# A change to a kernel

A Trainium2 kernel in raw Bass. Each change is traced through the code before it is run; then its result is given, and at the end why.

## The inputs

From the reference program:

~~~python
kernel_name = 'mk_gnn_preln_d1_gnn_r32_a49891'
_drawn_inputs = setup_inputs
def setup_inputs(seed: int=0):
    np.random.seed(seed)
    _w = jnp.asarray
    def _rec_inputs():
        import jax
        import jax.numpy as jnp
        _gk = jax.random.key(seed)
        x = -0.0006008 + 1.001 * jax.random.normal(jax.random.fold_in(_gk, 1), (3125, 256), jnp.float32)
        src = jax.random.randint(jax.random.fold_in(_gk, 2), (50000,), 0, 3125, jnp.int32)
        dst = jnp.minimum((3125 * jax.random.uniform(jax.random.fold_in(_gk, 3), (50000,)) ** 2.0).astype(jnp.int32), 99999)
        _o = jnp.argsort(dst, stable=True)
        src = src[_o]
        dst = dst[_o]
        return (x, src, dst)
    x, src, dst = _rec_inputs()
    def _L0_gnn_setup():
        import jax, jax.numpy as jnp
        import numpy as np
        N_NODES = 10000
        N_EDGES = 10000
        IN_CH = 256
        LATENT = 128
        OUT_CH = 256
        def _glorot(key, fan_in, fan_out):
            s = jnp.sqrt(2.0 / (fan_in + fan_out)).astype(jnp.float32)
            return jax.random.normal(key, (fan_in, fan_out), dtype=jnp.float32) * s
        def _sage_conv(x, src, dst, Wl, Wr, b):
            n = x.shape[0]
            agg = jax.ops.segment_sum(x[src], dst, num_segments=n)
            deg = jax.ops.segment_sum(jnp.ones_like(dst, dtype=x.dtype), dst, num_segments=n)
            mean = agg / jnp.maximum(deg, 1.0)[:, None]
            return mean @ Wl + x @ Wr + b
        key = jax.random.key(seed)
        ks = jax.random.split(key, 16)
        x = jax.random.normal(ks[0], (N_NODES, IN_CH), dtype=jnp.float32)
        edge_index = jax.random.randint(ks[1], (2, N_EDGES), 0, N_NODES, dtype=jnp.int64)
        dims = [(IN_CH, 2 * LATENT), (2 * LATENT, LATENT), (LATENT, 2 * LATENT), (2 * LATENT, OUT_CH)]
        params = {}
        for i, (fi, fo) in enumerate(dims, start=1):
            params[f'Wl{i}'] = _glorot(ks[2 + 3 * (i - 1)], fi, fo)
            params[f'Wr{i}'] = _glorot(ks[3 + 3 * (i - 1)], fi, fo)
            params[f'b{i}'] = jnp.zeros((fo,), dtype=jnp.float32)
        return {'x': x, 'edge_index': edge_index, **params}
    _L0_gnn_all = _L0_gnn_setup()
    _L0_gnn_in = {k: v for k, v in _L0_gnn_all.items() if k in ('Wl1', 'Wr1', 'b1', 'Wl2', 'Wr2', 'b2', 'Wl3', 'Wr3', 'b3', 'Wl4', 'Wr4', 'b4')}
    del _L0_gnn_all
    return {'x': x, 'src': src, 'dst': dst, 'L0_gnn_Wl1': _L0_gnn_in['Wl1'], 'L0_gnn_Wr1': _L0_gnn_in['Wr1'], 'L0_gnn_b1': _L0_gnn_in['b1'], 'L0_gnn_Wl2': _L0_gnn_in['Wl2'], 'L0_gnn_Wr2': _L0_gnn_in['Wr2'], 'L0_gnn_b2': _L0_gnn_in['b2'], 'L0_gnn_Wl3': _L0_gnn_in['Wl3'], 'L0_gnn_Wr3': _L0_gnn_in['Wr3'], 'L0_gnn_b3': _L0_gnn_in['b3'], 'L0_gnn_Wl4': _L0_gnn_in['Wl4'], 'L0_gnn_Wr4': _L0_gnn_in['Wr4'], 'L0_gnn_b4': _L0_gnn_in['b4']}
def setup_inputs(seed=0):
    import zlib
    import numpy as np
    out = dict(_drawn_inputs(seed))
    spreads = {'L0_gnn_b1': (0.0, 0.1),
     'L0_gnn_b2': (0.0, 0.1),
     'L0_gnn_b3': (0.0, 0.1),
     'L0_gnn_b4': (0.0, 0.1)}
    factors = {}
    for name, (base, spread) in spreads.items():
        noise = np.random.default_rng([zlib.crc32(name.encode()), seed]).standard_normal(out[name].shape)
        drawn = base * np.exp(spread * noise) if base else spread * noise
        out[name] = jnp.asarray(drawn.astype(out[name].dtype))
    for name, factor in factors.items():
        out[name] = (out[name] * factor).astype(out[name].dtype)
    return out
~~~

## The kernel

This version passes the check below. Parts that the changes do not touch are left out, as marked.

~~~python
import concourse.bass as bass
from concourse import mybir
from contextlib import ExitStack, contextmanager
class Order:
    def __init__(self, engine, semaphore):
        self.engine, self.semaphore, self.count, self.before = engine, semaphore, 0, 0
    def after(self, instruction):
        instruction.then_inc(self.semaphore, 1)
        self.count += 1
        self.engine.wait_ge(self.semaphore, self.before + self.count)
    @contextmanager
    def rounds(self, done_rounds, per_round, n_rounds):
        start = self.count
        self.before, self.count = done_rounds * per_round + start, 0
        yield
        assert self.count == per_round, (self.count, per_round)
        self.before, self.count = 0, start + per_round * n_rounds
def sage_stack_kernel(nc, x, src, dst, Wl1, Wr1, b1, Wl2, Wr2, b2, Wl3, Wr3, b3, Wl4, Wr4, b4, out):
    f32, f16, bf16, i32 = mybir.dt.float32, mybir.dt.float16, mybir.dt.bfloat16, mybir.dt.int32
    ALU, ACT, AX = mybir.AluOpType, mybir.ActivationFunctionType, mybir.AxisListType
    P = 128
    N, D = x.shape
    E = src.shape[0]
    F2 = Wl2.shape[1]
    NT = -(-N // P)
    TAIL = N - (NT - 1) * P
    TPC = 4
    CH = TPC * P
    NFULL = (NT - 1) // TPC
    NCH = NFULL + 1
    assert NFULL * TPC == NT - 1 and 0 < TAIL <= P
    ET = -(-E // P)
    EG = -(-ET // P)
    WIN = 8
    PAIRS = -(-N // (2 * WIN))
    NWIN = 2 * PAIRS
    WPC = CH // WIN
    WTAIL = NWIN - NFULL * WPC
    KEYS = WIN * NT
    NPAD = NWIN * WIN
    PAD_DST = NPAD - 1
    assert PAD_DST >= N
    WCOLS = 4
    WP = NWIN // WCOLS
    assert WP * WCOLS == NWIN and WP <= P
    RING = 4
    GROUPS = 3
    BATCH = 4
    STEPS = ([20, 11, 9, 8, 7, 6, 6, 6] + [5] * 8 + [4] * 8 + [3] * 96 + [2] * NWIN)[:NWIN]
    def pairs_of(c):
        return list(range(c * WPC // 2, min((c + 1) * WPC // 2, PAIRS)))
    def steps_of(pairs):
        return sum(STEPS[2 * w] + STEPS[2 * w + 1] for w in pairs)
    ORDER = [NFULL - 1, NFULL] + list(range(NFULL - 2, -1, -1))
    assert NCH % 2 == 1 and NCH >= 5
    DUE = {-1: ORDER[0:1], 0: ORDER[1:3], **{q: [ORDER[q + 1]] for q in range(2, NCH - 2)}}
    FILLS = {q: [w for c in DUE.get(q, []) for w in pairs_of(c)] for q in range(-1, NCH)}
    spread = pairs_of(ORDER[-1])
    even = sum(steps_of(FILLS[q] + spread * (q == 0)) for q in range(0, NCH)) / (NCH - 2)
    for q in [0] + list(range(2, NCH - 2)):
        more = []
        while steps_of(FILLS[q] + more + spread[-1:]) <= even:
            more.insert(0, spread.pop())
        FILLS[q] += more
    FILLS[NCH - 2] = spread
    DUE[NCH - 2] = [ORDER[-1]]
    FILL = [w for q in range(-1, NCH) for w in FILLS[q]]
    FILL_AT = {w: i for i, w in enumerate(FILL)}
    HOT_AT = {w: steps_of(FILL[:FILL_AT[w]]) for w in FILL}
    NSTEPS = -(-sum(STEPS) // RING) * RING
    assert KEYS <= 256 and P <= KEYS
    assert NSTEPS <= 1024
    RUNS = []
    for w in (2 * pair + half for pair in FILL for half in range(2)):
        at = HOT_AT[w // 2] + STEPS[w - 1] * (w % 2)
        if not RUNS or RUNS[-1][2] != STEPS[w] or RUNS[-1][0] + RUNS[-1][1] != w:
            RUNS.append([w, 0, STEPS[w], at])
        RUNS[-1][1] += 1
    AHEAD = 2
    def script(q):
        steps = [("step", (w, i)) for w in FILLS[q] for i in range(steps_of([w]))]
        events, taken = [], 0
        for k in range(NT):
            for half, kind in enumerate(("sum", "half")):
                events.append((kind, k))
                upto = min(len(steps), -(-len(steps) * (2 * k + half + 1) // (2 * (NT - AHEAD))))
                events += steps[taken:upto]
                taken = upto
        return events + [("summed", NT - 1)]
    def filled_after(q):
        return sum(len(FILLS[p]) for p in range(-1, q + 1))
    def hots_after(q):
        return steps_of(FILL[:filled_after(q)])
    TCOLS = (ET + max(STEPS) + BATCH + 1) // 2 * 2
    H0_SCALE = 2048.0
    FP16_ROOM = 32768.0
    EPS = 1e-5
    FAR = 1024.0
    ctx = ExitStack()
    with ctx:
        def sb(name, shape, dt):
            return ctx.enter_context(nc.sbuf_tensor(name, shape, dt))
        def pb(name, shape, dt):
            return ctx.enter_context(nc.psum_tensor(name, shape, dt))
        def sem(name):
            return ctx.enter_context(nc.semaphore(name))
        counts = sb("counts", [P, NT, NPAD], f16)
        H = sb("H", [P, NT, 2, D], f16)
# ... lines 109 to 114 left out
        hot_src = part[0].rearrange("p (g n r) -> p g n r", g=GROUPS, r=RING)
        hot_key = part[1].rearrange("p (g n r) -> p g n r", g=GROUPS, r=RING)
# ... lines 117 to 127 left out
        aggT = sb("aggT", [P, 2, CH], f32)
        selfT = sb("selfT", [P, 2, CH], f32)
        newT = sb("newT", [P, 2, CH], f32)
# ... lines 131 to 136 left out
        scale = columns[:, 5:8]
# ... lines 138 to 143 left out
        rdeg_columns = uppers[:, 2 * NCH * TPC:3 * NCH * TPC].rearrange("p (q t) -> p q t", t=TPC)
        ident32 = uppers[:, 3 * NCH * TPC:3 * NCH * TPC + P]
        heavy_key = uppers[:, 3 * NCH * TPC + P:]
        rstd, shift = norm_parts[:, 0, :, :], norm_parts[:, 1, :, :]
        def region(first, last, rows_):
            return taker([[k, first // 2, last // 2] for k in rows_])
        def taker(room):
            def take(*shape):
                size = 1
                for n in shape:
                    size *= n
                r = next(r for r in room if r[1] + size <= r[2])
                at = counts[:, r[0], :].bitcast(f32)[:, r[1]:r[1] + size]
                r[1] += size
                if len(shape) == 2:
                    at = at.rearrange("p (a b) -> p a b", a=shape[0])
                if len(shape) == 3:
                    at = at.rearrange("p (a b c) -> p a b c", a=shape[0], b=shape[1])
                return at
            return take
        XROWS = NCH
# ... lines 165 to 220 left out
        window_ps = pb("window_ps", [P, 2, 512], f32)
        degree_ps = pb("degree_ps", [P, 512], f32)
        agg_ps = pb("agg_ps", [P, 2, 512], f32)
        lin_ps = pb("lin_ps", [P, 2, 512], f32)
        turn_ps = pb("turn_ps", [P, 2 * TPC, P], f16)
        rdeg_d = nc.dram_tensor("rdeg_d", [1, NCH * CH], f32, kind="Internal").ap()
        hT_d = [nc.dram_tensor(f"hT{i}_d", [P, 2, NCH * CH], f32, kind="Internal").ap() for i in range(4)]
        H_d = [None] + [nc.dram_tensor(f"H{i}_d", [P, NT, 2 * w], f16, kind="Internal").ap()
# ... lines 229 to 280 left out
        rdeg_stored = sem("rdeg_stored")
        hT_stored = [sem(f"hT{i}_stored") for i in range(4)]
        L = range(5)
        self_loaded = [sem(f"self_loaded_{i}") for i in L]
# ... lines 285 to 296 left out
        H_loaded = [sem(f"H_loaded_{i}") for i in range(NCH)]
        x4_loaded = sem("x4_loaded")
        x4_biased = sem("x4_biased")
        out_made = sem("out_made")
        out_stored = sem("out_stored")
        AGG = [0, 2, 1, 1, 2]
        SELF = [0, 2, 2, 1, 2]
        NEW = [0, 2, 1, 2, 2]
        TURNS = [0, 1, 1, 2, 0]
        LIN = [0, 2, 1, 2, 2]
        NW = 12
        CONSTS_TURN, CONSTS_RANGE = 1, 7
        CONSTS_STEPS = CONSTS_RANGE + 3 * len(RUNS) + 2
        CONSTS = CONSTS_STEPS + 8
        LATE = 16 * 6
        x4 = newH[:, :, :, :].rearrange("p t h f -> p (t h f)").bitcast(f32).rearrange("p (t f) -> p t f", t=TPC)
        FULL = (CH, TPC)
        LAST = (TAIL, 1)
        def newH_flat(width):
            return newH[:, :, :, :].rearrange("p t h f -> p (t h f)")[:, 0:TPC * width].rearrange(
                "p (t w) -> p t w", t=TPC)
        def chunk_at(q):
            return ORDER[q] if isinstance(q, int) else q * -1 + NFULL
        def size_of(c):
            return LAST if isinstance(c, int) and c == NFULL else FULL
        def both(q, full, last):
            return full * q - (full - last if not isinstance(q, int) or q > 1 else 0)
        def over_places(eng, do):
            do(1, 1)
            do(2, 0)
            with eng.Fori(1, NCH // 2) as i:
                do(2 * i + 1, 1)
                do(2 * i + 2, 0)
        def chunk_cols(c, n):
            return bass.ds(c * CH, n)
        REST_AT = {1: (0, 4, 9), 2: (0, 8), 3: (0, 7, 11)}
        DEGREE_TURN_K, DEGREE_COPY_K = 12, 13
        LIN_K, NARROW_K, TURN_K = 2, 10, 18
        RELU_K, HIGH_K = 4, 12
        LOW_K, DEGREE_K, COPY_K = 14, 0, 20
        SLOTS = len(FILLS[-1]) // (NCH - 1)
        assert SLOTS >= 5
        block = ctx.enter_context(nc.Block())
        @block.sync
        def _(sp):
            full = E // P // P * P
            more = E // P - full
            rest = E - (full + more) * P
            for rows_, edges, loaded in ((dst_rows, dst, dst_loaded), (src_rows, src, src_loaded)):
                sp.dma_start(rows_[:, 0:full // P, :],
                             edges[0:full * P].rearrange("(g p e) -> p g e", p=P, e=P)).then_inc(loaded, 16)
                sp.wait_ge(pads_set, 2)
                sp.dma_start(rows_[0:more, full // P, :],
                             edges[full * P:(full + more) * P].rearrange("(p e) -> p e", e=P)
                             ).then_inc(loaded, 16)
                sp.dma_start(rows_[more:more + 1, full // P, 0:rest],
                             edges[(full + more) * P:E].rearrange("(p e) -> p e", p=1)).then_inc(loaded, 16)
            def load_x(c):
                n, t = size_of(c)
                if n == CH:
                    sp.dma_start(x_in[c], x_chunk(c)).then_inc(x_loaded[c], 16)
                else:
                    sp.wait_ge(tail_cleared, 1)
                    sp.dma_start(x_in[c][0:n, 0, :], x[c * CH:N, :]).then_inc(x_loaded[c], 16)
            def x_chunk(c):
                return x[chunk_cols(c, CH), :].rearrange("(t p) f -> p t f", p=P)
            def store_h0T(c):
                n, t = size_of(c)
                sp.wait_ge(h0T_copied, 2 * (c + 1))
                sp.dma_start(hT_d[0][:, :, chunk_cols(c, n)], newT[:, :, 0:n]).then_inc(hT_stored[0], 16)
            for c in range(NCH):
                load_x(c)
            nw = 0
            def small(dst_ap, src_ap, scattered=False):
                nonlocal nw
                nw += 1
                sp.dma_start(dst_ap, src_ap, allow_slow_non_contiguous=scattered).then_inc(weights_loaded, 16)
            for i, w in enumerate((Wl1, Wr1)):
                small(W14[:, i, :, :], w.rearrange("(k p) n -> p k n", p=P))
            for i, w in enumerate((Wl2, Wr2)):
                small((Wl2_sb[:, :, :], Wr2s)[i], w.rearrange("(k p) n -> p k n", p=P))
            for i, w in enumerate((Wl3, Wr3)):
                small(W3s[i], w)
            small(bT[:, 0:2], b1.rearrange("(k p) -> p k", p=P), True)
            small(bT[:, 2:3], b2.rearrange("(k p) -> p k", p=P), True)
            small(bT[:, 3:5], b3.rearrange("(k p) -> p k", p=P), True)
            for i, b in enumerate((b1, b2, b3)):
                small(bias_rows[i][:, 0:b.shape[0]],
                      b.rearrange("(o n) -> o n", o=1).broadcast_to([P, b.shape[0]]))
            assert nw == NW
            for c in range(NCH):
                store_h0T(c)
            for l in (1, 2, 3, 4):
                sp.wait_ge(hT_stored[l - 1], 16 * NCH)
                def load_self(q):
                    c = chunk_at(q)
                    n, t = size_of(c)
                    sp.dma_start(selfT[:, 0:SELF[l], 0:n], hT_d[l - 1][:, 0:SELF[l], chunk_cols(c, n)]
                                 ).then_inc(self_loaded[l], 16)
                def load_rdeg(q):
                    c = chunk_at(q)
                    n, t = size_of(c)
                    sp.dma_start(rdeg[:, 0:n], rdeg_d[0:1, chunk_cols(c, n)].broadcast_to([P, n])
                                 ).then_inc(rdeg_loaded[l], 16)
                def store_rdeg(q):
                    c = ORDER[q]
                    n, t = size_of(c)
                    rows_ = P if n == CH else n
                    sp.dma_start(rdeg_d[0, c * CH:c * CH + n].rearrange("(t p) -> p t", p=rows_),
                                 rdeg_columns[0:rows_, q, 0:t], allow_slow_non_contiguous=True
                                 ).then_inc(rdeg_stored, 16)
                def store_new(q):
                    c = chunk_at(q)
                    n, t = size_of(c)
                    sp.wait_ge(relu_done[l], NEW[l] * (q + 1))
                    sp.dma_start(hT_d[l][:, 0:NEW[l], chunk_cols(c, n)], newT[:, 0:NEW[l], 0:n]
                                 ).then_inc(hT_stored[l], 16)
                def store_H(q):
                    c = chunk_at(q)
                    n, t = size_of(c)
                    sp.wait_ge(turn_copied[l], TURNS[l] * (q + 1))
                    sp.dma_start(H_d[l][:, bass.ds(c * TPC, t), :], newH_flat(2 * F2 * TURNS[l])[:, 0:t, :]
                                 ).then_inc(H_stored[l], 16)
                def store_out(q):
                    c = chunk_at(q)
                    n, t = size_of(c)
                    sp.wait_ge(out_made, both(q + 1, 2, 1))
                    o = newT[:, :, :].rearrange("p a b -> p (a b)").rearrange("p (t f) -> p t f", t=TPC)
                    if n == CH:
                        sp.dma_start(out[chunk_cols(c, CH), :].rearrange("(t p) f -> p t f", p=P), o
                                     ).then_inc(out_stored, 16)
                    else:
                        sp.dma_start(out[c * CH:N, :], o[0:n, 0, :]).then_inc(out_stored, 16)
                def load_x4(q):
                    c = chunk_at(q)
                    n, t = size_of(c)
                    if n == CH:
                        sp.dma_start(x4[:, :, :], x_chunk(c)).then_inc(x4_loaded, 16)
                    else:
                        sp.dma_start(x4[0:n, 0, :], x[c * CH:N, :]).then_inc(x4_loaded, 16)
                def after(q, last=False):
                    sp.wait_ge(lin_done[l], both(q + 1, LIN[l], 1 if l == 4 else LIN[l]))
                    if not last:
# ... lines 440 to 489 left out
        def _(pool):
# ... lines 491 to 499 left out
            def numbers(ap, pattern, base=0, rows=0):
                nonlocal made
                made += 1
                nc.gpsimd.iota(ap, pattern=pattern, base=base, channel_multiplier=rows,
                               allow_small_or_imprecise_dtypes=True).then_inc(consts_made, 1)
            def fill(ap, value):
                nonlocal made
                made += 1
                nc.gpsimd.memset(ap, value).then_inc(consts_made, 1)
# ... lines 509 to 532 left out
            made += 1
            nc.gpsimd.tensor_copy(ident16[:, :], ident32[:, :]).then_inc(consts_made, 1)
            assert made == CONSTS, (made, CONSTS)
            for c in range(NCH):
# ... lines 537 to 542 left out
            def bias_x(q):
                n, t = size_of(chunk_at(q))
                pool.wait_ge(x4_loaded, 16 * (q + 1))
                for i in range(t):
                    q = P if n == CH else n
                    nc.gpsimd.tensor_tensor(x4[0:q, i, :], x4[0:q, i, :], b4rows[0:q, :], ALU.add
                                            ).then_inc(x4_biased, 1)
            bias_x(0)
            bias_x(1)
            with pool.Fori(2, NCH) as q:
                bias_x(q)
        def heavy_group(q):
            return (hots_after(q) // RING + 1) % GROUPS
        def heavy_registers(eng, name):
            return ([eng.alloc_register(f"{name}_plan{i}") for i in range(2)],
                    [eng.alloc_register(f"{name}_heavy{c}") for c in range(NCH)])
        def load_heavy(eng, regs):
            eng.wait_ge(plan_made, 3)
            eng.load(regs[1], heavy[0:1, :])
        def heavy_windows(eng, c, regs, do):
            n_heavy = eng.snap(regs[1][c], min_val=0, max_val=WPC)
            with eng.If(n_heavy > 0):
                with eng.Fori(0, n_heavy) as i:
                    w = (c * WPC + i).with_bounds(min_val=0, max_val=NWIN - 1)
                    eng.load(regs[0], plan[0:1, bass.ds(w, 1), :])
                    do(w, eng.snap(regs[0][0], min_val=0, max_val=ET + max(STEPS)),
                       eng.snap(regs[0][1], min_val=1, max_val=ET))
        @block.vector
        def _(dve):
# ... lines 572 to 585 left out
            def h0_moments(c):
                n, t = size_of(c)
                dve.wait_ge(x_loaded[c], 16)
                if c > 0:
                    dve.wait_ge(moments_made, TPC * c)
                for i in range(t):
                    order.after(v.bn_stats(stats[:, i, :], x_in[c][:, i, :])) if i == t - 1 else v.bn_stats(
                        stats[:, i, :], x_in[c][:, i, :])
                for i in range(t):
                    v.bn_aggr(moments[c][:, i, :], stats[:, i, :]).then_inc(moments_made, 1)
            def h0_shift(c):
                n, t = size_of(c)
                dve.wait_ge(root_made, c + 1)
                order.after(v.reciprocal(rstd[:, c, 0:t], rstd[:, c, 0:t]))
                v.scalar_tensor_tensor(out=shift[:, c, 0:t], in0=moments[c][:, 0:t, 0], scalar=-1.0,
                                       in1=rstd[:, c, 0:t], op0=ALU.mult, op1=ALU.mult).then_inc(shift_made, 1)
# ... lines 602 to 622 left out
            dve.wait_ge(ranges_turned, 1)
            v.tensor_copy(lo_row, degree_ps[:, 0:NWIN]).then_inc(lo_copied, 1)
            dve.wait_ge(lo_copied, 1)
            dve.wait_ge(consts_made, CONSTS_STEPS)
# ... lines 627 to 635 left out
            dve.wait_ge(edges_turned, 2)
            v.tensor_copy(edge_key, window_ps[:, 0, 0:TCOLS]).then_inc(edge_tables, 1)
            v.tensor_copy(edge_src, window_ps[:, 1, 0:TCOLS]).then_inc(edge_tables, 1)
            h0_shift(0)
            h0_moments(1)
# ... lines 641 to 672 left out
            def row_norm(into, row):
                order.after(v.tensor_tensor(sq_row[:, 0:row.shape[-1]], row, row, ALU.mult))
                v.tensor_reduce(out=into, in_=sq_row[:, 0:row.shape[-1]], axis=AX.X, op=ALU.add
                                ).then_inc(rows_summed, 1)
            def with_bias(width, i):
                order.after(v.scalar_tensor_tensor(out=bound_b[:, 0:width], in0=bias_rows[i][:, 0:width], scalar=-1.0,
                                                   in1=bias_rows[i][:, 0:width], op0=ALU.mult, op1=ALU.max))
                order.after(v.tensor_tensor(bound[:, 0:width], bound[:, 0:width], bound_b[:, 0:width], ALU.add))
            def square_weights():
                dve.wait_ge(weights_loaded, 16 * NW)
                for i in range(2):
                    v.tensor_tensor(wsq1[i], W14[:, i, :, :], W14[:, i, :, :], ALU.mult)
                    w2 = (Wl2_sb[:, :, :], Wr2s)[i]
                    v.tensor_tensor(wsq2[i], w2, w2, ALU.mult)
                    v.tensor_tensor(wsq3[i], W3s[i], W3s[i], ALU.mult).then_inc(squares_made, 1)
            def bound_h1():
                dve.wait_ge(norms_made, 1)
                order.after(v.tensor_tensor(bound, norm1[0], norm1[1], ALU.add))
                order.after(v.tensor_single_scalar(bound, bound, float(D) ** 0.5, ALU.mult))
                with_bias(D, 0)
                row_norm(rownorm[:, 0:1], bound)
            def bound_h2():
                dve.wait_ge(rows_rooted, 1)
                dve.wait_ge(norms_made, 2)
                b2_ = bound[:, 0:F2]
                order.after(v.tensor_scalar(b2_, norm2[0], rownorm[:, 1:2], None, ALU.mult))
                order.after(v.tensor_reduce(out=tops[:, 0:1], in_=b2_, axis=AX.X, op=ALU.max))
                order.after(v.scalar_tensor_tensor(out=b2_, in0=norm2[1], scalar=rownorm[:, 1:2], in1=b2_,
                                                   op0=ALU.mult, op1=ALU.add))
                with_bias(F2, 1)
                order.after(v.tensor_reduce(out=tops[:, 1:2], in_=b2_, axis=AX.X, op=ALU.max))
                row_norm(rownorm[:, 2:3], b2_)
            def bound_h3():
                dve.wait_ge(rows_rooted, 2)
                dve.wait_ge(norms_made, 3)
                order.after(v.tensor_tensor(bound, norm3[0], norm3[1], ALU.add))
                order.after(v.tensor_scalar(bound, bound, rownorm[:, 3:4], None, ALU.mult))
                with_bias(D, 2)
                order.after(v.tensor_reduce(out=tops[:, 2:3], in_=bound, axis=AX.X, op=ALU.max))
                order.after(v.tensor_scalar(tops, tops, 1e-30, 1.0 / FP16_ROOM, ALU.max, ALU.mult))
                order.after(v.reciprocal(tops, tops))
                order.after(v.tensor_single_scalar(scale[:, :].bitcast(i32), tops.bitcast(i32), 0x7F800000,
                                                   ALU.bitwise_and))
                v.reciprocal(unscale[:, 1:4], scale[:, :]).then_inc(scales_made, 1)
            regs = heavy_registers(dve, "dve")
            batches = dve.alloc_register("dve_batches")
# ... lines 719 to 721 left out
            def step(w, i):
                at = HOT_AT[w] + i
                if at % RING > 0:
                    return
                group = at // RING
                if group >= GROUPS:
                    dve.wait_ge(hot_used, (group - GROUPS + 1) * RING)
                v.tensor_tensor(hot_src[:, group % GROUPS, :, :], numbers_to[:, 0:P, :],
                                step_src[:, at:at + RING].unsqueeze(1).broadcast_to([P, P, RING]), ALU.is_equal)
                v.tensor_tensor(hot_key[:, group % GROUPS, :, :], numbers_to,
                                step_key[:, at:at + RING].unsqueeze(1).broadcast_to([P, KEYS, RING]),
                                ALU.is_equal).then_inc(hot_made, 1)
# ... lines 734 to 774 left out
            def low_part(l, q, h):
                n, t = size_of(chunk_at(q))
                dve.wait_ge(high_done[l], TURNS[l] * q + h + 1)
                v.scalar_tensor_tensor(out=partsT[:, 1, 0:n], in0=(lin_ps if l == 1 else newT)[:, h, 0:n],
                                       scalar=scale[:, l - 1:l], in1=partsT[:, 0, 0:n], op0=ALU.mult,
                                       op1=ALU.subtract).then_inc(low_done[l], 1)
            def copy_turned(l, q, h):
                n, t = size_of(chunk_at(q))
                dve.wait_ge(turned[l], TURNS[l] * q + h + 1)
                if h == 0 and (not isinstance(q, int) or q > 0):
                    dve.wait_ge(H_stored[l], 16 * q)
                rows_ = P if n == CH else n
                to = newH_flat(2 * F2 * TURNS[l])[0:rows_, 0:t, :].rearrange(
                    "p t (a f) -> p t a f", a=2)[:, :, :, h * P:(h + 1) * P]
                v.tensor_copy(to, turn_ps[0:rows_, 0:2 * t, :].rearrange("p (t a) f -> p t a f", a=2)
                              ).then_inc(turn_copied[l], 1)
            def degrees(q):
                n, t = size_of(chunk_at(q))
                rows_ = P if n == CH else n
                dve.wait_ge(degree_done, q + 1)
                order.after(v.tensor_scalar(rdeg_columns[0:rows_, q, 0:t], lin_ps[0:rows_, 0, 0:2 * t].rearrange(
                    "p (t a) -> p t a", a=2)[:, :, 0], 1.0, None, ALU.max))
                v.reciprocal(rdeg_columns[0:rows_, q, 0:t], rdeg_columns[0:rows_, q, 0:t]).then_inc(degree_inverted, 1)
            dve.wait_ge(step_tables, 2 * -(-NSTEPS // 512))
            dve.wait_ge(consts_made, CONSTS)
# ... lines 800 to 830 left out
            def add_out(q):
                n, t = size_of(chunk_at(q))
                dve.wait_ge(x4_biased, both(q + 1, TPC, 1))
                if not isinstance(q, int) or q > 0:
                    dve.wait_ge(out_stored, 16 * q)
                rows_ = P if n == CH else n
                o = newT[:, :, :].rearrange("p a b -> p (a b)").rearrange("p (t f) -> p t f", t=TPC)
                for g, (at, k) in enumerate(((0, 2), (2, 2)) if n == CH else ((0, 1),)):
                    dve.wait_ge(lin_done[4], both(q, 2, 1) + g + 1)
                    v.tensor_tensor(o[0:rows_, at:at + k, :],
                                    lin_ps[0:rows_, g, 0:k * D].rearrange("p (t f) -> p t f", t=k),
                                    x4[0:rows_, at:at + k, :], ALU.add).then_inc(out_made, 1)
            for l in (2, 3, 4):
                def place(q, bank):
                    n, t = size_of(chunk_at(q))
                    scale_agg(l, q, bank)
                    if l == 2:
                        dve.wait_ge(lin_done[2], q + 1)
                        if not isinstance(q, int) or q > 0:
                            dve.wait_ge(hT_stored[2], 16 * q)
                        v.tensor_tensor(newT[:, 1, 0:n], lin_ps[:, 0, 0:n], aggT[:, 0, 0:n], ALU.add
                                        ).then_inc(summed, 1)
                    for h in range(TURNS[l]):
# ... lines 854 to 860 left out
        def _(act):
# ... lines 862 to 864 left out
            def h0_root(c):
                n, t = size_of(c)
                act.wait_ge(moments_made, TPC * c + t)
                a.activation(rstd[:, c, 0:t], moments[c][:, 0:t, 1], ACT.Sqrt, bias=eps[:, 0:1],
                             scale=H0_SCALE ** -2).then_inc(root_made, 1)
            def h0_relu(c, tiles):
                n, t = size_of(c)
                act.wait_ge(shift_made, c + 1)
                for i in tiles:
                    if i < t:
                        a.activation(x_in[c][:, i, :], x_in[c][:, i, :], ACT.Relu, bias=shift[:, c, i:i + 1],
                                     scale=rstd[:, c, i:i + 1]).then_inc(h0_made, 1)
            def h0_high_part(c):
                n, t = size_of(c)
                act.wait_ge(h0_made, TPC * c + t)
                a.activation(H[:, c * TPC:c * TPC + t, 0, :], x_in[c][:, 0:t, :], ACT.Copy).then_inc(h0_high, 1)
            def h0_copy(c, f):
                n, t = size_of(c)
                act.wait_ge(h0_turned, 2 * c + f + 1)
                if c > 0:
                    act.wait_ge(hT_stored[0], 16 * c)
                a.activation(newT[:, f, 0:t * P], lin_ps[:, f, 0:t * P], ACT.Copy, scale=1 / H0_SCALE
                             ).then_inc(h0T_copied, 1)
            def norms(i):
                into, width = ((norm1, D), (norm2, F2), (norm3, D))[i]
                act.wait_ge(squares_summed, i + 1)
                for j in range(2):
                    ins = a.activation(into[j], lin_ps[:, i % 2, j * width:(j + 1) * width], ACT.Sqrt)
                ins.then_inc(norms_made, 1)
            def root_row(i):
                act.wait_ge(rows_summed, i + 1)
                a.activation(rownorm[:, 2 * i + 1:2 * i + 2], rownorm[:, 2 * i:2 * i + 1], ACT.Sqrt
                             ).then_inc(rows_rooted, 1)
            def step(w, i):
                if i < steps_of([w]) - 1:
                    return
                act.wait_ge(window_counted, FILL_AT[w] + 1)
                a.activation(counts[:, :, 2 * w * WIN:2 * (w + 1) * WIN].rearrange("p t (a w) -> p a t w", a=2),
                             window_ps[:, FILL_AT[w] % 2, 0:2 * KEYS].rearrange("p (a w t) -> p a t w", a=2, w=WIN),
                             ACT.Copy).then_inc(window_stored, 1)
            regs = heavy_registers(act, "act")
            done_heavy = act.alloc_register("act_heavy")
            act.reg_mov(done_heavy, 0)
            def heavy_of(q):
                def store(w, first, n):
                    act.wait_ge(heavy_counted, act.snap(done_heavy, min_val=0, max_val=NWIN) + 1)
                    a.activation(counts[:, :, bass.ds(w * WIN, WIN)],
                                 window_ps[:, 0, 0:KEYS].rearrange("p (w t) -> p t w", w=WIN),
                                 ACT.Copy).then_inc(heavy_stored, 1)
                    act.reg_add(done_heavy, done_heavy, 1)
                for c in DUE.get(q, []):
                    heavy_windows(act, c, regs, store)
            def copy_degrees(q):
                n, t = size_of(chunk_at(q))
                act.wait_ge(degree_turned, q + 1)
                if q > 0:
                    act.wait_ge(agg_scaled[1], 2 * q)
                a.activation(rdeg[:, 0:n], degree_ps[:, 0:n], ACT.Copy).then_inc(rdeg_made, 1)
            def relu(l, q):
                n, t = size_of(chunk_at(q))
                bias = {1: 0, 2: 2, 3: 3}[l]
                if not isinstance(q, int) or q > 0:
                    act.wait_ge(hT_stored[l], 16 * q)
                    act.wait_ge(low_done[l], TURNS[l] * q)
                for h in range(NEW[l]):
# ... lines 930 to 937 left out
            def high_part(l, q, h):
                n, t = size_of(chunk_at(q))
                if l == 1:
                    act.wait_ge(narrow_done, q + 1)
                else:
                    act.wait_ge(relu_done[l], NEW[l] * q + h + 1)
                if not (isinstance(q, int) and q == 0 and h == 0):
                    act.wait_ge(turned[l], TURNS[l] * q + h)
                a.activation(partsT[:, 0, 0:n], (lin_ps if l == 1 else newT)[:, h, 0:n], ACT.Copy,
                             scale=scale[:, l - 1:l]).then_inc(high_done[l], 1)
            act.wait_ge(edge_rows_ready, 1)
            a.activation(within_half, within_f, ACT.Copy, scale=0.5).then_inc(edge_halves, 1)
            act.wait_ge(edge_rows_ready, 2)
            a.activation(key_high, key_f, ACT.Copy, scale=0.5).then_inc(edge_halves, 1)
            h0_root(0)
            for c in range(2):
# ... lines 954 to 995 left out
                def place(q, bank):
                    relu(l, q)
                    for h in range(TURNS[l]):
                        high_part(l, q, h)
# ... lines 1000 to 1002 left out
        def _(pe):
# ... lines 1004 to 1016 left out
            def turn_range(column):
                for h in range(WCOLS):
                    last = m(degree_ps[:, h * WP:(h + 1) * WP], column[0:WP, h:h + 1].broadcast_to([WP, P]),
                             ident32[0:WP, 0:WP], start=True, stop=True)
                last.then_inc(ranges_turned, 1)
            pe.wait_ge(ranges_found, 1)
            turn_range(lo)
            def h0_turn(c):
                n, t = size_of(c)
                pe.wait_ge(h0_made, TPC * c + t)
                if c > 0:
                    pe.wait_ge(h0T_copied, 2 * c)
                for f in range(2):
                    for i in range(t):
                        last = nc.tensor.transpose(lin_ps[:, f, i * P:(i + 1) * P],
                                                   x_in[c][:, i, f * P:(f + 1) * P], ident32[:, :])
                    last.then_inc(h0_turned, 1)
# ... lines 1034 to 1049 left out
            def squares(i):
                sq, width, halves = ((wsq1, D, 2), (wsq2, F2, 2), (wsq3, D, 1))[i]
                pe.wait_ge(squares_made, 2)
                if i == 0:
                    pe.wait_ge(h0T_copied, 2 * NCH)
                if i == 2:
                    pe.wait_ge(norms_made, 1)
                for j in range(2):
                    for k in range(halves):
                        last = m(lin_ps[:, i % 2, j * width:(j + 1) * width], ones32,
                                 sq[j][:, k, :] if halves == 2 else sq[j], start=(k == 0), stop=(k == halves - 1))
                last.then_inc(squares_summed, 1)
            def open_window(bank):
                m(window_ps[:, bank, 2 * KEYS:2 * KEYS + 2], ones16[:, :], ones16[:, 0:2], start=True, stop=False)
            def close_window(bank, done):
                m(window_ps[:, bank, 2 * KEYS:2 * KEYS + 2], ones16[:, :], ones16[:, 0:2], start=False,
                  stop=True).then_inc(done, 1)
            def step(w, i):
                at, k = FILL_AT[w], HOT_AT[w] + i
                if i == 0:
                    if at >= 2:
                        pe.wait_ge(window_stored, at - 1)
                    open_window(at % 2)
                cols = slice(0, KEYS) if i < STEPS[2 * w] else slice(KEYS, 2 * KEYS)
                if k % RING == 0:
                    pe.wait_ge(hot_made, k // RING + 1)
                m(window_ps[:, at % 2, cols], hot_src[:, k // RING % GROUPS, :, k % RING],
                  hot_key[:, k // RING % GROUPS, :, k % RING], start=False, stop=False).then_inc(hot_used, 1)
                if i == steps_of([w]) - 1:
                    close_window(at % 2, window_counted)
            regs = heavy_registers(pe, "pe")
            batches = pe.alloc_register("pe_batches")
            done_heavy = pe.alloc_register("pe_heavy")
            pe.reg_mov(batches, 0)
            pe.reg_mov(done_heavy, 0)
            pe.sem_inc(batch_used, 1)
            pe.sem_inc(heavy_stored, 1)
            def heavy_of(q):
                if not DUE.get(q):
                    return
                pe.wait_ge(window_stored, filled_after(q))
                def add(w, first, n):
                    pe.wait_ge(heavy_stored, pe.snap(done_heavy, min_val=0, max_val=NWIN) + 1)
                    open_window(0)
                    m(window_ps[:, 0, 0:KEYS].rearrange("p (w t) -> p t w", w=WIN), ident16[:, :],
                      counts[:, :, bass.ds(w * WIN, WIN)], start=False, stop=False)
                    with pe.Fori(0, n):
                        pe.wait_ge(batch_made, pe.snap(batches, min_val=0, max_val=NWIN * ET) + 1)
                        for j in range(BATCH):
                            last = m(window_ps[:, 0, 0:KEYS], hot_src[:, heavy_group(q), :, j], hot_key[:, heavy_group(q), :, j], start=False,
                                     stop=False)
                        last.then_inc(batch_used, 1)
                        pe.reg_add(batches, batches, 1)
                    close_window(0, heavy_counted)
                    pe.reg_add(done_heavy, done_heavy, 1)
                for c in DUE[q]:
                    heavy_windows(pe, c, regs, add)
                pe.wait_ge(heavy_stored, pe.snap(done_heavy, min_val=0, max_val=NWIN) + 1)
            def lin(l, q):
                n, t = size_of(chunk_at(q))
                pe.wait_ge(agg_scaled[l], AGG[l] * (q + 1))
                pe.wait_ge(self_loaded[l], 16 * (q + 1))
                if l == 2 and isinstance(q, int) and q == 0:
                    pe.wait_ge(late_loaded, LATE)
                if l == 4:
                    if not isinstance(q, int) or q > 0:
                        pe.wait_ge(out_made, both(q, 2, 1))
                    for g in range(2 if n == CH else 1):
                        for i in range(2 if n == CH else 1):
                            rows_ = P if n == CH else n
                            node = (2 * g + i) * P
                            ops = [(aggT[:, k, node:node + rows_], W14[:, 0, k, :]) for k in range(2)]
                            ops += [(selfT[:, k, node:node + rows_], W14[:, 1, k, :]) for k in range(2)]
                            for j, (h, w) in enumerate(ops):
                                last = m(lin_ps[0:rows_, g, i * D:(i + 1) * D], h, w, start=(j == 0),
                                         stop=(j == len(ops) - 1))
                        last.then_inc(lin_done[4], 1)
                    return
                if l > 1 and (not isinstance(q, int) or q > 0):
                    pe.wait_ge(relu_done[l], NEW[l] * q)
                for h in range(1 if l == 2 else 2):
                    cols = slice(h * P, (h + 1) * P)
                    if l == 1:
                        ops = [(W14[:, 0, k, cols], aggT[:, k, 0:n]) for k in range(2)]
                        ops += [(W14[:, 1, k, cols], selfT[:, k, 0:n]) for k in range(2)]
                    elif l == 2:
                        ops = [(Wr2_sb[:, k, :], selfT[:, k, 0:n]) for k in range(2)]
                    else:
                        ops = [(W3[:, 0, cols], aggT[:, 0, 0:n]), (W3[:, 1, cols], selfT[:, 0, 0:n])]
                    for i, (w, r) in enumerate(ops):
                        last = m(lin_ps[:, h, 0:n], w, r, start=(i == 0), stop=(i == len(ops) - 1))
                    last.then_inc(lin_done[l], 1)
            def narrow(q):
                n, t = size_of(chunk_at(q))
                pe.wait_ge(relu_done[1], 2 * (q + 1))
                for k in range(2):
                    last = m(lin_ps[:, 0, 0:n], Wl2_sb[:, k, :], newT[:, k, 0:n], start=(k == 0), stop=(k == 1))
                last.then_inc(narrow_done, 1)
            def turn(l, q, h):
                n, t = size_of(chunk_at(q))
                pe.wait_ge(low_done[l], TURNS[l] * q + h + 1)
                if not (isinstance(q, int) and q == 0 and h == 0):
                    pe.wait_ge(turn_copied[l], TURNS[l] * q + h)
                rows_ = P if n == CH else n
                for i in range(t):
                    for part in range(2):
                        last = nc.tensor.transpose(turn_ps[0:rows_, 2 * i + part, :],
                                                   partsT[:, part, i * P:i * P + rows_], ident16[:, :])
                last.then_inc(turned[l], 1)
            def add_sources(l, q, bank, k, first, final, halves=None):
                c = chunk_at(q)
                n, t = size_of(c)
                H_of = H if AGG[l] == 2 else Hn
                for h in halves or range(AGG[l]):
                    for part in range(2):
                        last = m((agg_ps, window_ps)[bank][:, h, 0:n], H_of[:, k, part, h * P:(h + 1) * P],
                                 counts[:, k, chunk_cols(c, n)], start=first and part == 0,
                                 stop=final and part == 1)
                    if final:
                        last.then_inc(agg_done[l], 1)
            def add_degrees(q):
# ... lines 1171 to 1173 left out
                if q == 0:
                    pe.wait_ge(h0T_copied, 2 * NCH)
                elif q == 1:
                    pe.wait_ge(norms_made, 3)
                else:
                    pe.wait_ge(low_done[1], q - 1)
                for i in range(t):
                    for k in range(NT):
                        last = m(lin_ps[0:rows_, 0, 2 * i:2 * i + 2], counts[:, k, bass.ds((c * TPC + i) * P, rows_)],
                                 ones16[:, 0:2], start=(k == 0), stop=(k == NT - 1))
                last.then_inc(degree_done, 1)
            def turn_degrees(q):
                n, t = size_of(chunk_at(q))
                rows_ = P if n == CH else n
                pe.wait_ge(degree_inverted, q + 1)
                if q >= 1:
                    pe.wait_ge(rdeg_made, q)
                for i in range(t):
                    last = m(degree_ps[:, i * P:i * P + rows_], rdeg_columns[0:rows_, q, i:i + 1].broadcast_to([rows_, P]),
                             ident32[0:rows_, 0:rows_], start=True, stop=True)
                last.then_inc(degree_turned, 1)
            pe.wait_ge(step_tables, 2 * -(-NSTEPS // 512))
            for i, w in enumerate(FILLS[-1]):
                if i % SLOTS == 0 and i // SLOTS + 1 < NCH:
                    h0_turn(i // SLOTS + 1)
                for j in range(steps_of([w])):
                    step(w, j)
            load_heavy(pe, regs)
            heavy_of(-1)
            pe.wait_ge(h0_low, NCH)
            for q in range(NCH):
                pe.wait_ge(window_stored, filled_after(q - 1))
                add_degrees(q)
                if q >= 1:
                    pe.wait_ge(agg_scaled[1], 2 * q)
                for kind, k in script(q):
                    if kind == "step":
                        step(*k)
                    if kind == "half":
                        add_sources(1, q, 0, k, k == 0, k == NT - 1, halves=(1,))
                    if kind != "sum":
                        continue
                    if k == 1:
                        pe.wait_ge(degree_inverted, q + 1)
                    add_sources(1, q, 0, k, k == 0, k == NT - 1, halves=(0,))
                    if q == 0 and k in (2, 3, 7):
                        squares((2, 3, 7).index(k))
                    if k == DEGREE_TURN_K:
                        turn_degrees(q)
                    if q >= 1 and k == LIN_K:
                        lin(1, q - 1)
                    if q >= 1 and k == NARROW_K:
                        narrow(q - 1)
                    if q >= 1 and k == TURN_K:
                        turn(1, q - 1, 0)
                heavy_of(q)
            def rest(l, q):
                return {1: {1: [lambda: lin(1, q)], 8: [lambda: narrow(q)], 14: [lambda: turn(1, q, 0)]},
                        2: {6: [lambda: lin(2, q)], 18: [lambda: turn(2, q, 0)]},
                        3: {6: [lambda: lin(3, q)], 16: [lambda: turn(3, q, 0)], 22: [lambda: turn(3, q, 1)]},
                        4: {4: [lambda: lin(4, q)]}}[l]
            for l in (2, 3, 4):
                def place(q, bank):
                    between = rest(l, q - 1)
                    if not isinstance(q, int) or q > 1:
                        pe.wait_ge(agg_scaled[l], AGG[l] * (q - 1))
                    for k in range(NT):
                        add_sources(l, q, bank, k, k == 0, k == NT - 1)
                        for do in between.get(k, []):
                            do()
# ... lines 1244 to 1253 left out
_INS = ['x', 'src', 'dst'] + [f'L0_gnn_{w}{i}' for i in (1, 2, 3, 4) for w in ('Wl', 'Wr', 'b')]
def kernel(**inputs):
# ... lines 1256 to 1261 left out
    for name in _INS:
        a = _np.ascontiguousarray(inputs[name])
        arrays[f"in_{name}_dram"] = a
        args.append(nc.dram_tensor(f"in_{name}_dram", a.shape, _mybir.dt.from_np(a.dtype), kind="ExternalInput").ap())
    args.append(nc.dram_tensor("out_0_dram", inputs['x'].shape, _mybir.dt.float32, kind="ExternalOutput").ap())
# ... lines 1267 to 1270 left out
~~~

## The check

Each version is built for the chip and then run in the instruction-level simulator with its race detector on. The run must end, and the outputs must be finite and agree with the reference within bounds. A version can fail by a data race, a semaphore race, a deadlock, NaN or inf, wrong values, a read of memory that it has not written, or a refusal by the build. The simulator fills memory that was never written with NaN and refuses most reads of bytes that still belong to an earlier tile.

## Change 1, to the kernel above

~~~diff
--- before.py
+++ after.py
@@ -56,7 +56,7 @@
     DUE = {-1: ORDER[0:1], 0: ORDER[1:3], **{q: [ORDER[q + 1]] for q in range(2, NCH - 2)}}
     FILLS = {q: [w for c in DUE.get(q, []) for w in pairs_of(c)] for q in range(-1, NCH)}
     spread = pairs_of(ORDER[-1])
-    even = sum(steps_of(FILLS[q] + spread * (q == 0)) for q in range(0, NCH)) / (NCH - 2)
+    even = 1.03 * sum(steps_of(FILLS[q] + spread * (q == 0)) for q in range(0, NCH)) / (NCH - 2)
     for q in [0] + list(range(2, NCH - 2)):
         more = []
         while steps_of(FILLS[q] + more + spread[-1:]) <= even:
@@ -312,6 +312,8 @@
         x4 = newH[:, :, :, :].rearrange("p t h f -> p (t h f)").bitcast(f32).rearrange("p (t f) -> p t f", t=TPC)
         FULL = (CH, TPC)
         LAST = (TAIL, 1)
+        def h0T(c):
+            return (newT, aggT)[c % 2]
         def newH_flat(width):
             return newH[:, :, :, :].rearrange("p t h f -> p (t h f)")[:, 0:TPC * width].rearrange(
                 "p (t w) -> p t w", t=TPC)
@@ -363,7 +365,7 @@
             def store_h0T(c):
                 n, t = size_of(c)
                 sp.wait_ge(h0T_copied, 2 * (c + 1))
-                sp.dma_start(hT_d[0][:, :, chunk_cols(c, n)], newT[:, :, 0:n]).then_inc(hT_stored[0], 16)
+                sp.dma_start(hT_d[0][:, :, chunk_cols(c, n)], h0T(c)[:, :, 0:n]).then_inc(hT_stored[0], 16)
             for c in range(NCH):
                 load_x(c)
             nw = 0
@@ -881,9 +883,9 @@
             def h0_copy(c, f):
                 n, t = size_of(c)
                 act.wait_ge(h0_turned, 2 * c + f + 1)
-                if c > 0:
-                    act.wait_ge(hT_stored[0], 16 * c)
-                a.activation(newT[:, f, 0:t * P], lin_ps[:, f, 0:t * P], ACT.Copy, scale=1 / H0_SCALE
+                if c > 1:
+                    act.wait_ge(hT_stored[0], 16 * (c - 1))
+                a.activation(h0T(c)[:, f, 0:t * P], lin_ps[:, f, 0:t * P], ACT.Copy, scale=1 / H0_SCALE
                              ).then_inc(h0T_copied, 1)
             def norms(i):
                 into, width = ((norm1, D), (norm2, F2), (norm3, D))[i]
~~~

### Trace

1. Hunks in order.
 - `even` gains a factor 1.03. It moves window pairs of chunk `ORDER[-1]` among `FILLS`, hence `FILL_AT`, `HOT_AT`, `RUNS` and `hots_after`.
 - The new `h0T(c)` is `newT` for even c, `aggT` for odd c.
 - `store_h0T` on SP reads `h0T(c)`; its semaphore is still `hT_stored[0]`.
 - `h0_copy` on ScalarE writes `h0T(c)`. Its wait becomes `16 * (c - 1)` for c > 1.

2. The sizes: N=3125 gives NT=25, TAIL=53, NFULL=6, NCH=7, `ORDER=[5,6,4,3,2,1,0]`, PAIRS=196, NWIN=392.
 Chunk steps are 277 for chunk 0, 184 for chunk 1, 128 each for 2 to 5, and 16 for chunk 6.
 The sum without `FILLS[-1]` is 861, so `even` goes from 172.2 to 177.4.
 - q=0 starts at 144 and takes 5 pairs of 6, reaching 174.
 - q=2 starts at 128 and takes 8, reaching 176.
 - q=3 takes 7, reaching 170; the next pair (windows 22, 23) costs 8, and 178 is too much.
 - q=4 has 184 and takes none.
 - q=5 gets the remaining 12 pairs, 145 steps.

3. Does the new distribution break a count? Every pair still appears once. The sum of steps stays 989 and NSTEPS 992, under 1024. `FILLS[-1]` keeps 32 pairs, so `SLOTS` = 32 // 6 = 5 passes its assert. `CONSTS` is computed from `len(RUNS)`. Chunk 0 is due at q=5, when the rest is filled.
 `hots_after(0)` becomes 302, in mid-group; `heavy_group` takes group 302 // 4 + 1 = 76, which spares the partly used group 75. The formula addresses that case. `plan_heavy` is left out, so its waits are not judged. Nothing printed fails here.

4. Are the operands legal? `aggT` is `[P, 2, CH]` f32, the same shape as `newT`. ScalarE reads PSUM and writes SBUF fp32, and the DMA reads SBUF. For chunk 6, t=1, columns 0 to 127 are written and 0 to 52 stored. This closes.

5. Does each store read finished bytes? SP waits `h0T_copied` at 2(c+1); ScalarE increments it twice per chunk, in FIFO order. Store 0 waits 2, store 3 waits 8, store 6 waits 14. Closed by `sp.wait_ge(h0T_copied, 2 * (c + 1))`. PE's reuse of `lin_ps` stays behind `pe.wait_ge(h0T_copied, 2 * c)`.

6. May `h0_copy(c)` overwrite its buffer? Copy 0 and copy 1 have no storage wait and use different buffers. Copy 2 overwrites `newT`, which store 0 reads, and waits `hT_stored[0] >= 16`. Copy 3 overwrites `aggT` and waits 32; copy 6 waits 80.
 Does 16 mean that store 0 is done? Store 1 is issued once `h0T_copied` reaches 4. Copy 1 needs only `h0_turned` at 3 and 4, and `h0_turn(1)` needs `h0_made` and `h0T_copied >= 2`. None of these depends on store 0. The SP loop has no wait on `hT_stored[0]` between the stores. Stores 0 and 1 can therefore be in flight together, both incrementing one semaphore.

7. The Trainium skill's DMA page says that a DMA's semaphore climbs by pieces as its engines finish, that completion is not FIFO per issuing engine, and that with two DMAs in flight on one semaphore a wait for the first can be filled by the second's early completions. Here, for example, 12 counts of store 0 and 4 of store 1 meet 16 while part of store 0 still reads `newT`. The same holds for copy 3 at 32 with stores 1 and 2, through copy 6 at 80 with stores 4 and 5.
 In the old code copy c waited `16 * c`, the total of every store issued so far, so only one store was in flight and the wait was unambiguous. The suspicion stands: the wait can be met by different increments.

8. Who writes `aggT` next? `scale_agg` for layer 1, whose body is left out. Store 5 reads `aggT`; SP waits `hT_stored[0]` at `16 * NCH` before loading `selfT`, but that orders `lin`, not visibly the scaling. A data race there is possible; the printed lines do not decide it.

9. Weighing: the fill change closes by its counts and the copies into the two buffers are legal. The ambiguous wait in `h0_copy`, met first at c=2, follows from the program structure on every schedule, because nothing orders store 1 after store 0. It comes before the possible `aggT` reuse race in layer 1. The forecast is a semaphore race on `hT_stored[0]`.

Verdict before the run: it fails with a semaphore race (chance of passing: 8 in 100).

### Result

The version failed with a semaphore race.

~~~text
SemaphoreRace: Activation (I-2652) waits for semaphore $158 hT0_stored >= 16, which can be met by SP (I-81) (incremented it to 16) and also by SP (I-83) (incremented it to 32): on hardware the wait may pass after either.
~~~

## Trying a fix

Steps 6 and 7 found it: I-2652 is the c=2 copy waiting for 16, I-81 store 0, I-83 store 1, both on `hT_stored[0]`. Store c must wait for 16 * c. Step 8's unordered `aggT` reuse is closed by a PE wait before layer 1.

~~~diff
--- before.py
+++ after.py
@@ -366,4 +366,6 @@
                 n, t = size_of(c)
                 sp.wait_ge(h0T_copied, 2 * (c + 1))
+                if c > 0:
+                    sp.wait_ge(hT_stored[0], 16 * c)
                 sp.dma_start(hT_d[0][:, :, chunk_cols(c, n)], h0T(c)[:, :, 0:n]).then_inc(hT_stored[0], 16)
             for c in range(NCH):
@@ -1176,4 +1178,5 @@
                 if q == 0:
                     pe.wait_ge(h0T_copied, 2 * NCH)
+                    pe.wait_ge(hT_stored[0], 16 * NCH)
                 elif q == 1:
                     pe.wait_ge(norms_made, 3)
~~~

Each store's increments now follow the ones that a copy counts, while copy c may still overlap store c - 1. Totals stay at 112. The PE wait precedes every layer 1 `agg_done`, so scaling follows store 5; it needs only finished copies and SP's stores, hence no cycle. Remaining risk: a left-out alias or early use of `aggT`, or the heavy-window waits under the new fill. Chance of passing: 82 in 100.

The patched version passed the check.

The run confirms both waits together, not on a chip. The SP wait cures the fault, keeping both buffers and the factor, and gives up overlap between stores. The PE wait was not tested alone and rests on left-out `scale_agg`: "unordered" was a guess. It counts store 6 too; `16 * (NCH - 1)` would cover store 5. "Store c must wait for 16 * c" is too strong: one semaphore per buffer would also do.

## Why change 1 failed

An increment that a wait did not count is safe if it is ordered after the wait, or after the increments that the wait counted. Store 1's increments were neither. The Trainium skill's DMA page gives the reason: completions are not FIFO per issuing engine.

Before the change, `act.wait_ge(hT_stored[0], 16 * c)` held back copy c, and with it store c, until all earlier stores had finished.

On a chip, `newT` could be overwritten while store 0 still reads it, leaving wrong data in `hT_d[0]`; not run.

The trace in hindsight. Steps 6 and 7 decided it.

Steps 2 and 3 miscount.
- Step 2, "277 for chunk 0": 73+40+32+40*3 = 265.
- "861": 849, so `even` goes from 169.8 to about 174.9, not "172.2 to 177.4".
- "takes 8, reaching 176": q=2 takes 7, reaching 170.
- "(windows 22, 23) costs 8, and 178": at q=3 the next pair is windows 24 and 25, 6 steps, 176.
- "remaining 12 pairs, 145 steps": 13 pairs, 151.
- Step 3, "stays 989 and NSTEPS 992": 977 and 980, still under 1024.

Step 8's `aggT` doubt, resting on left-out `scale_agg`, is not settled by the runs; the patched version orders that reuse through its PE wait if `scale_agg` waits for `agg_done`, which is not printed.

To carry over. When a change double-buffers the source of DMA stores and relaxes the reuse wait by one round, check whether two stores can then be in flight on one semaphore. If so, a wait below the total issued does not identify which store finished, unless the later store is issued only after that wait, or only after the counted ones have finished.
